# A change to a kernel

A Trainium2 kernel in raw Bass. Each change is traced through the code before it is run; then its result is given, and at the end why.

## The inputs

From the reference program:

~~~python
kernel_name = 'mk_xattn_ffn_d2_seqx_r4_6b503f'
~~~

The reference program's inputs, by name, type and shape:

~~~text
x: float32 [16, 256, 256]
ctx_1024: float32 [16, 256, 256]
mask_SxS2_bk1: bool [256, 256]
L0_xattn_q_w: float32 [256, 256]
L0_xattn_q_b: float32 [256]
L0_xattn_k_w: float32 [256, 256]
L0_xattn_k_b: float32 [256]
L0_xattn_v_w: float32 [256, 256]
L0_xattn_v_b: float32 [256]
L0_xattn_o_w: float32 [256, 256]
L0_xattn_o_b: float32 [256]
L0_ffn_U1: float32 [256, 64]
L0_ffn_V1: float32 [64, 1024]
L0_ffn_b1: float32 [1024]
L0_ffn_U2: float32 [1024, 64]
L0_ffn_V2: float32 [64, 256]
L0_ffn_b2: float32 [256]
L1_xattn_Wq: float32 [256, 256]
L1_xattn_bq: float32 [256]
L1_xattn_Wk: float32 [256, 256]
L1_xattn_bk: float32 [256]
L1_xattn_Wv: float32 [256, 256]
L1_xattn_bv: float32 [256]
L1_xattn_Wo: float32 [256, 256]
L1_xattn_bo: float32 [256]
L1_ffn_clip_x: float32 [1]
L1_ffn_clip_down: float32 [1]
L1_ffn_w_gate: float32 [704, 256]
L1_ffn_w_up: float32 [704, 256]
L1_ffn_w_down: float32 [256, 704]
~~~

## The kernel

This version passes the check below. Parts that the changes do not touch are left out, as marked.

~~~python
from contextlib import ExitStack
import concourse.bass as bass
from concourse import mybir
F32 = mybir.dt.float32
BF16 = mybir.dt.bfloat16
U8 = mybir.dt.uint8
ALU = mybir.AluOpType
ACT = mybir.ActivationFunctionType
AX = mybir.AxisListType
RMAX = bass.bass_isa.ReduceOp.max
P = 128
NB, S, D = 16, 256, 256
NH, HD = 16, 16
TT = S // P
KD = D // P
HH = 8
RANK, FF = 64, 1024
NF = FF // P
INTER = 704
NI = -(-INTER // P)
GROUPS = 8
GT = NB * TT // GROUPS
GN = GT * P
EPS = 1e-5
MASKED = -1e9
QMAX = 127.0
ROUND = 1.5 * 2.0 ** 23
SLOT_PARTS = ((0, 0), (0, 1), (1, 0), (1, 1), (0, 2), (2, 0))
SLOTS = len(SLOT_PARTS)
STACK = SLOTS * HD
ROWS = STACK + 3
LAG = 6
B_MAX, B_EXP, B_CTX, B_TURN = 0, 2, 4, 6
TURNS = [(0, "x_rows", 1, "xn_t_ready", 1, 1), (0, "max_rows_1", -1, "max_rows_ready", 2, 2),
         (1, "ctx_cols_0", -2, "ctx_normed", 4, 2), (2, "ctx_cols_1", -2, "ctx_normed", 4, 4),
# ... lines 36 to 38 left out
JOBS = [job[1] for job in TURNS]
FIRST, LAST = -1, NB + 1
FULL = range(2, NB - 2)
class Batch:
    def __init__(self, pair, k, n=NB):
        self.pair, self.k, self.n = pair, k, n
    def __add__(self, more):
        return Batch(self.pair, self.k + more, self.n)
    @property
    def looped(self):
        return not isinstance(self.pair, int)
    @property
    def exists(self):
        return self.looped or 0 <= self.k < self.n
    @property
    def first(self):
        return not self.looped and self.k == 0
    @property
    def parity(self):
        return self.k % 2
    def times(self, per, plus):
        return self.pair * (2 * per) + (per * self.k + plus)
    def pairs(self, per, plus):
        return self.pair * per + (per * (self.k // 2) + plus)
def turns_before(step, job):
    before = sum(0 <= t + turn[2] < NB for t in range(FIRST, FULL.start if step.looped else step.k) for turn in TURNS)
    if step.looped:
        return step.times(len(TURNS), before - len(TURNS) * FULL.start + JOBS.index(job))
    return before + sum(0 <= step.k + turn[2] < NB for turn in TURNS[:JOBS.index(job)])
def turn_ahead(step, job):
    at = JOBS.index(job)
    for back in range(2, 3 * len(TURNS), 2):
        steps, n = divmod(at - back, len(TURNS))
        _, _, rel, *signal = TURNS[n]
        b = step + (steps + rel)
        if b.exists and (step + steps).k >= FIRST or step.looped:
            return (b, *signal)
    return None
def run_steps(eng, step, first, last):
    for t in range(first, FULL.start):
        step(Batch(0, t))
    with eng.Fori(FULL.start // 2, FULL.stop // 2) as pair:
        step(Batch(pair, 0))
        step(Batch(pair, 1))
    for t in range(FULL.stop, last + 1):
        step(Batch(0, t))
def run_groups(eng, step, first=-1, last=GROUPS):
    for g in range(first, 2):
        step(Batch(0, g, GROUPS))
    with eng.Fori(1, GROUPS // 2 - 1) as pair:
        step(Batch(pair, 0, GROUPS))
        step(Batch(pair, 1, GROUPS))
    for g in range(GROUPS - 2, last + 1):
        step(Batch(0, g, GROUPS))
def run_layers(eng, layer, ffn):
    start, step = layer(0)
    start()
    run_steps(eng, step, FIRST, LAST - 1)
    group_step = ffn()
    group_step(Batch(0, -1, GROUPS))
    step(Batch(0, LAST))
    run_groups(eng, group_step, 0, GROUPS - 3)
    start, step = layer(1)
    start()
    group_step(Batch(0, GROUPS - 2, GROUPS))
    step(Batch(0, FIRST))
    group_step(Batch(0, GROUPS - 1, GROUPS))
    group_step(Batch(0, GROUPS, GROUPS))
    run_steps(eng, step, 0, LAST)
def build(nc, x, ctx_t, mask, mask_t, attn, U1, V1, b1, U2, V2, b2, clip_x, clip_down, w_gate, w_up, w_down, out):
    stack = ExitStack()
    with stack:
        def sb(name, shape, dt, where=stack):
            return where.enter_context(nc.sbuf_tensor(name, shape, dt))
        def sem(name):
            return stack.enter_context(nc.semaphore(name))
        ps = stack.enter_context(nc.psum_tensor("ps", [P, 8, 512], F32))
        def turn(job):
            return ps[:, B_TURN + JOBS.index(job) % 2, :]
# ... lines 118 to 124 left out
        xn_all = sb("xn_all", [P, NB * TT, D], F32)
# ... lines 126 to 129 left out
        w_scale = sb("w_scale", [P, 3, NI], F32)
        wd_row = sb("wd_row", [P, D], F32)
        round_c = sb("round_c", [P, 1], F32)
        clip = sb("clip", [P, 2], F32)
        sig = sb("sig", [P, 2], F32)
        qstats = sb("qstats", [P, TT, 6], F32)
        qmv = sb("qmv", [P, TT, 2], F32)
# ... lines 137 to 139 left out
        def sbe(name, shape, dt):
            return sb(name, shape, dt, early)
# ... lines 142 to 192 left out
        def from_spare(words, width):
            spare_at[0] += words
            return spare[:, spare_at[0] - words:spare_at[0]], width
# ... lines 196 to 200 left out
        early.close()
        h_sb = sb("h_sb", [P, NI, NB * S], F32)
        amax = sb("amax", [P, GROUPS, NI], F32)
        top = sb("top", [P, 2], F32)
        top_all = sb("top_all", [P, 2], F32)
        scale = sb("scale", [P, 2, 2], F32)
        inv = sb("inv", [P, 2], F32)
        gate_up_scale = sb("gate_up_scale", [P, 2, NI], F32)
        xr = sb("xr", [P, 2, GT, D], F32)
        xq = sb("xq", [P, 2, GT, D], BF16)
        xq_t = sb("xq_t", [P, 2, KD, GN], BF16)
        silu = sb("silu", [P, 2, GN], F32)
        hq = sb("hq", [P, 2, NI, GN], BF16)
        down = xr[:, 0, :, :].rearrange("p (h t) d -> p h t d", h=2)
        s = {}
        names = """const_built weights_in mask_in mask_built open_counted bv_spread bv_projected bias_folded
# ... lines 217 to 219 left out
            ffn_weights_in f_stats f_rstd f_xn f_biased f_rows_written f_xn_t f_low1_written f_low1
            f_hidden_written f_hidden f_hidden_used f_low2 f_out_written f_added
            w_raw_in clip_in w_chain w_int_ready w_turn_written w_turn_read sig_ready
            q_stats q_rstd q_xn q_amax q_top q_all inv_ready gate_up_scaled down_scale_ready h_max_cleared xr_rounded xr_clipped xq_ready xq_t_written xq_t_ready
            gate_up_written silu_ready h_ready h_max h_rounded h_clipped hq_ready down_written down_scaled
            y_added out_done""".split()
        for n in names:
            s[n] = sem(n)
# ... lines 228 to 232 left out
        SPLIT_OPS = (5, 4)
        CONST = 9
        block = stack.enter_context(nc.Block())
        def of(L, b, per, plus=0):
            return b.times(per, per * NB * L + plus)
        def of_pair(L, b, per, plus=0):
            return b.pairs(per, per * (NB // 2) * L + plus)
        def turn_of(L, step, job):
            n = turns_before(step, job)
            return n + L * len(TURNS) * NB
        def wait_apart(eng, signal, value):
            if isinstance(value, int):
                eng.wait_ge(signal, value)
                return
            value = eng.snap(value)
            eng.wait_ge(s["mask_in"], 32)
            eng.wait_ge(signal, value)
        def ring(b, m):
            return 2 * b.parity + m
        @block.sync
        def _(sp):
# ... lines 254 to 276 left out
                    def max_rows(b, m):
                        wait_apart(sp, s["max_rows_ready"], of(L, b, 2, m + 1))
                        sp.dma_start(q_stack[STACK:ROWS, ring(b, m), :, :],
                                     nm_rows[0:3 * HH, m, :]).then_inc(max_in[ring(b, m)], 16)
# ... lines 281 to 314 left out
            for g in range(GROUPS):
                sp.wait_ge(s["y_added"], 2 * g + 2)
                nb = GT // TT
                sp.dma_start(out[nb * g:nb * g + nb].rearrange("b (t p) d -> p (b t) d", p=P),
                             x_sb[:, GT * g:GT * g + GT, :]).then_inc(s["out_done"], 16)
            sp.wait_ge(s["out_done"], 16 * GROUPS)
        @block.gpsimd
        def _(pool):
            nc.gpsimd.memset(ident[:, :], 0.0).then_inc(s["const_built"], 1)
            nc.gpsimd.memset(ones_bf[:, :], 1.0).then_inc(s["const_built"], 1)
            nc.gpsimd.memset(ones_f[:, :], 1.0).then_inc(s["const_built"], 1)
            nc.gpsimd.memset(neg_half[:, :], -0.5).then_inc(s["const_built"], 1)
            nc.gpsimd.memset(round_c[:, :], ROUND).then_inc(s["const_built"], 1)
            pool.wait_ge(s["const_built"], 5)
            nc.gpsimd.memset(qk_stack[STACK:P, :, :, 1, :], 1.0).then_inc(s["const_built"], 1)
            pool.wait_ge(s["const_built"], 6)
            nc.gpsimd.memset(v_sb[:, :, :, :, HD:], 1.0).then_inc(s["const_built"], 1)
            pool.wait_ge(s["const_built"], 7)
            nc.gpsimd.affine_select(out=ident[:, :], in_=ident[:, :], compare_op=ALU.not_equal, fill=1.0, base=0,
                                    pattern=[[-1, P]], channel_multiplier=1).then_inc(s["const_built"], 1)
            pool.wait_ge(s["const_built"], 8)
            nc.gpsimd.tensor_copy(ident_bf[:, :], ident[:, :]).then_inc(s["const_built"], 1)
            pool.wait_ge(s["weights_in"], 16 * 16)
            for L in range(2):
                nc.gpsimd.tensor_scalar(bq4[L][:, :], bq[L][:, :], 0.25, 0.0, ALU.mult, ALU.add).then_inc(s["const_built"], 1)
            def layer(L):
                def normalise(b):
                    wait_apart(pool, s["ln_stats"], of(L, b, 4, 4))
                    nc.gpsimd.tensor_scalar(var_eps[:, 0:TT], mean_var[:, 0:TT, 1], 1.0, EPS, ALU.mult, ALU.add)\
                        .then_inc(s["ln_rstd"], 1)
                    pool.wait_ge(s["ln_rstd"], of(L, b, 2, 1))
                    nc.gpsimd.tensor_tensor(rstd[:, 0:TT], var_eps[:, 0:TT], neg_half[:, 0:TT], ALU.pow)\
                        .then_inc(s["ln_rstd"], 1)
                def add_bias(b):
                    pool.wait_ge(s["xn_ready"], of(L, b, TT, TT))
                    tiles = x_sb[:, bass.ds(b.times(TT, 0), TT), :] if b.looped else x_sb[:, TT * b.k:TT * b.k + TT, :]
                    nc.gpsimd.tensor_tensor(tiles, tiles, bo[L][:, :].unsqueeze(1).broadcast_to([P, TT, D]), ALU.add)\
                        .then_inc(s["x_biased"], 1)
# ... lines 353 to 373 left out
                def final_rstd(b):
                    wait_apart(pool, s["q_stats"], b.times(2 * TT, 2 * TT))
                    nc.gpsimd.tensor_scalar(qve[:, :], qmv[:, :, 1], 1.0, EPS, ALU.mult, ALU.add).then_inc(s["q_rstd"], 1)
                    pool.wait_ge(s["q_rstd"], b.times(2, 1))
                    nc.gpsimd.tensor_tensor(qrstd[:, :], qve[:, :], neg_half[:, 0:TT], ALU.pow).then_inc(s["q_rstd"], 1)
                def step(t):
                    if (t + 2).exists:
                        normalise(t + 2)
                    if (t + 1).exists:
                        for m in range(2):
                            split_half(t + 1, m)
                    if L == 1 and (t + -2).exists:
                        final_rstd(t + -2)
                    if (t + 2).exists:
                        add_bias(t + 2)
                def start():
                    normalise(Batch(0, 0))
                    add_bias(Batch(0, 0))
                return start, step
            def ffn():
                def step(g):
                    b = g + 1
                    if not b.exists:
                        return
                    wait_apart(pool, s["f_stats"], b.times(2 * GT, 2 * GT))
                    nc.gpsimd.tensor_scalar(fvar_eps[:, :], fmean_var[:, :, 1], 1.0, EPS, ALU.mult, ALU.add)\
                        .then_inc(s["f_rstd"], 1)
                    pool.wait_ge(s["f_rstd"], b.times(2, 1))
                    nc.gpsimd.tensor_tensor(frstd[:, :], fvar_eps[:, :], neg_half[:, :], ALU.pow).then_inc(s["f_rstd"], 1)
                    pool.wait_ge(s["f_xn"], b.times(GT, GT))
                    tiles = x_sb[:, bass.ds(b.times(GT, 0), GT), :] if b.looped else x_sb[:, GT * b.k:GT * b.k + GT, :]
                    nc.gpsimd.tensor_tensor(tiles, tiles, b2_sb[:, :].unsqueeze(1).broadcast_to([P, GT, D]), ALU.add)\
                        .then_inc(s["f_biased"], 1)
                return step
            def quantised():
                pool.wait_ge(s["q_top"], 1)
                nc.gpsimd.partition_all_reduce(top_all[:, 0:1], top[:, 0:1], P, RMAX).then_inc(s["q_all"], 1)
                def rows(g):
                    b = g + 1
                    if not b.exists:
                        return
                    wait_apart(pool, s["xr_clipped"], b.times(1, 1))
                    if (b + -2).exists:
                        wait_apart(pool, s["xq_t_ready"], b.times(1, -1))
                    nc.gpsimd.tensor_scalar(xq[:, b.parity, :, :], xr[:, b.parity, :, :], 1.0, -ROUND, ALU.mult, ALU.add)\
                        .then_inc(s["xq_ready"], 1)
                run_groups(pool, rows)
                pool.wait_ge(s["q_top"], 2)
                nc.gpsimd.partition_all_reduce(top_all[:, 1:2], top[:, 1:2], P, RMAX).then_inc(s["q_all"], 1)
                for g in range(GROUPS):
                    pool.wait_ge(s["h_clipped"], 2 * g + 2)
                    if g >= 2:
                        pool.wait_ge(s["down_written"], 2 * (g - 1))
                    full = INTER // P
                    nc.gpsimd.tensor_scalar(hq[:, g % 2, 0:full, :], h_sb[:, 0:full, GN * g:GN * g + GN], 1.0, -ROUND,
                                            ALU.mult, ALU.add).then_inc(s["hq_ready"], 1)
                    rest = INTER - full * P
                    nc.gpsimd.tensor_scalar(hq[0:rest, g % 2, full, :], h_sb[0:rest, full, GN * g:GN * g + GN], 1.0, -ROUND,
                                            ALU.mult, ALU.add).then_inc(s["hq_ready"], 1)
            pool.wait_ge(s["open_counted"], 2)
            pool.wait_ge(s["bias_folded"], 2)
            run_layers(pool, layer, ffn)
            quantised()
        @block.scalar
        def _(act):
            full = INTER // P
            rest = INTER - full * P
            def copy_weights(part):
                act.wait_ge(s["w_turn_written"], part + 1)
                if part < 2:
                    for k in range(KD):
# ... lines 445 to 458 left out
                        def wait_turn(job):
                            act.wait_ge(s["turn_written"], turn_of(L, t, job) + 1)
# ... lines 461 to 527 left out
            def quantised():
                act.wait_ge(s["inv_ready"], 1)
                act.wait_ge(s["gate_up_scaled"], 4)
                def rows(g):
                    b = g + 1
                    if b.exists:
                        tiles = xn_all[:, bass.ds(b.times(GT, 0), GT), :] if b.looped else xn_all[:, GT * b.k:GT * b.k + GT, :]
                        nc.scalar.activation(tiles, tiles, ACT.Identity, bias=round_c[:, :], scale=inv[:, 0:1])\
                            .then_inc(s["xr_rounded"], 1)
                    if not g.exists:
                        return
                    for i in range(NI):
                        M = min(P, INTER - i * P)
                        act.wait_ge(s["gate_up_written"], g.times(NI, i + 1))
                        if i >= 2 or not g.first:
                            act.wait_ge(s["h_ready"], g.times(NI, i - 1))
                        nc.scalar.activation(silu[0:M, i % 2, :], ps[0:M, i % 2, :], ACT.Silu,
                                             scale=gate_up_scale[0:M, 0, i:i + 1]).then_inc(s["silu_ready"], 1)
                run_groups(act, rows)
                act.wait_ge(s["inv_ready"], 2)
                full = INTER // P
                rest = INTER - full * P
                for g in range(GROUPS):
                    for t in (h_sb[:, 0:full, GN * g:GN * g + GN], h_sb[0:rest, full, GN * g:GN * g + GN]):
                        M = t.shape[0]
                        nc.scalar.activation(t, t, ACT.Identity, bias=round_c[0:M, :], scale=inv[0:M, 1:2])\
                            .then_inc(s["h_rounded"], 1)
            act.wait_ge(s["clip_in"], 32)
            nc.scalar.activation(sig[:, :], clip[:, :], ACT.Sigmoid).then_inc(s["sig_ready"], 1)
            act.wait_ge(s["const_built"], 11)
            run_layers(act, layer, ffn)
            quantised()
        @block.vector
        def _(dve):
# ... lines 562 to 568 left out
                .then_inc(s["mask_built"], 1)
            dve.wait_ge(s["open_counted"], 1)
            nc.vector.tensor_scalar(open_q[:, :], first_turn[:, 0:S], 1.0, None, ALU.min).then_inc(s["open_counted"], 1)
            dve.wait_ge(s["const_built"], 11)
            for L in range(2):
                nc.vector.tensor_tensor(bv_cols[L][:, :, :], ones_f[:, :].unsqueeze(1).broadcast_to([P, KD, P]),
                                        bv[L][:, :].unsqueeze(2).broadcast_to([P, KD, P]), ALU.mult)\
# ... lines 576 to 581 left out
                def tiles(b, n, of_n):
                    if b.looped:
                        return x_sb[:, bass.ds(b.times(TT, n), of_n), :]
                    return x_sb[:, TT * b.k + n:TT * b.k + n + of_n, :]
                def ln_stats(b):
                    if L == 1 and not b.looped and b.k in (0, TT):
                        dve.wait_ge(s["f_added"], (1, GROUPS)[b.k // TT])
                    if L == 0 and not b.looped and b.k in (0, 1, 2, 3):
                        for n in ((0,), (), (1, 2), (3,))[b.k]:
                            dve.wait_ge(x_in[n], 16)
                    for n in range(TT):
                        nc.vector.bn_stats(stats[:, n, :], tiles(b, n, 1)[:, 0, :]).then_inc(s["ln_stats"], 1)
                def ln_aggregate(b):
                    wait_apart(dve, s["ln_stats"], of(L, b, 4, TT))
                    for n in range(TT):
                        nc.vector.bn_aggr(mean_var[:, n, :], stats[:, n, :]).then_inc(s["ln_stats"], 1)
                def ln_rows(b):
                    dve.wait_ge(s["ln_rstd"], of(L, b, 2, 2))
                    if (b + -1).exists:
                        dve.wait_ge(s["xn_t_ready"], of(L, b, 1))
                    for n in range(TT):
                        nc.vector.tensor_scalar(xn[:, n, :], tiles(b, n, 1)[:, 0, :], mean_var[:, n, 0:1],
                                                rstd[:, n:n + 1], ALU.subtract, ALU.mult).then_inc(s["xn_ready"], 1)
                def step(t):
                    def wait_turn(job):
                        dve.wait_ge(s["turn_written"], turn_of(L, t, job) + 1)
                    def normalise_ctx(b, q):
                        wait_turn(f"ctx_cols_{q}")
                        if (b + -1).exists:
                            dve.wait_ge(s["ctx_nt_ready"], of(L, b, 1))
                        heads = turn(f"ctx_cols_{q}").rearrange("p (h c) -> p h c", h=NH)
                        nc.vector.reciprocal(inv_sum[:, q, :], heads[:, :, HD]).then_inc(s["ctx_normed"], 1)
                        dve.wait_ge(s["ctx_normed"], of(L, b, 2 * TT, 2 * q + 1))
                        nc.vector.tensor_tensor(ctx_n[:, q, :].rearrange("p (h c) -> p h c", h=NH), heads[:, :, 0:HD],
                                                inv_sum[:, q, :].unsqueeze(2).broadcast_to([P, NH, HD]), ALU.mult)\
                            .then_inc(s["ctx_normed"], 1)
# ... lines 618 to 642 left out
                                    nc.vector.bn_stats(qstats[:, n, :], tiles(b, n, 1)[:, 0, :]).then_inc(s["q_stats"], 1)
# ... lines 644 to 676 left out
                def start():
                    for work in (ln_stats, ln_aggregate, ln_rows):
                        work(Batch(0, 0))
                return start, step
            def group_tiles(t, b, n=0, many=GT):
                if b.looped:
                    return t[:, bass.ds(b.times(GT, n), many), :]
                return t[:, GT * b.k + n:GT * b.k + n + many, :]
# ... lines 685 to 687 left out
            def weight_scales():
                dve.wait_ge(s["w_raw_in"], 16 * 5)
                for n, M, a, z in parts:
                    nc.vector.tensor_reduce(w_inv[0:M, n, a:z], raw[n][0:M, a:z, :], AX.X, ALU.max,
                                            apply_absolute_value=True).then_inc(s["w_chain"], 1)
                dve.wait_ge(s["w_chain"], 5)
                for n, M, a, z in parts:
                    nc.vector.tensor_scalar(w_scale[0:M, n, a:z], w_inv[0:M, n, a:z], 1.0 / QMAX, None, ALU.mult)\
                        .then_inc(s["w_chain"], 1)
                dve.wait_ge(s["w_chain"], 10)
                for n, M, a, z in parts:
                    nc.vector.reciprocal(w_inv[0:M, n, a:z], w_scale[0:M, n, a:z]).then_inc(s["w_chain"], 1)
# ... lines 700 to 712 left out
            def ffn():
                def step(g):
# ... lines 715 to 724 left out
                    if b.exists:
# ... lines 726 to 728 left out
                        nc.vector.tensor_tensor(tiles, ps[:, 2:4, :].rearrange("p a (t d) -> p (a t) d", d=D), tiles,
                                                ALU.add).then_inc(s["f_added"], 1)
                    b = g + 1
                    if b.exists:
# ... lines 733 to 735 left out
                        for n in range(GT):
                            nc.vector.tensor_scalar(fxn[:, n, :], group_tiles(x_sb, b, n, 1)[:, 0, :], fmean_var[:, n, 0:1],
                                                    frstd[:, n:n + 1], ALU.subtract, ALU.mult).then_inc(s["f_xn"], 1)
                        dve.wait_ge(s["f_low1_written"], b.times(1, 1))
                        nc.vector.tensor_copy(low1[:, :], ps[0:RANK, 4, :]).then_inc(s["f_low1"], 1)
                    if not g.looped and g.k in (0, 1):
                        (weight_scales, weight_integers)[g.k]()
                    if g.exists:
                        dve.wait_ge(s["f_hidden_used"], g.times(NF, NF))
                        nc.vector.tensor_copy(low2[:, :], ps[0:RANK, 5, :]).then_inc(s["f_low2"], 1)
                return step
            def quantised():
                full = INTER // P
                rest = INTER - full * P
                def act_scale(n, values):
                    nc.vector.tensor_reduce(top[:, n:n + 1], values, AX.X if n == 0 else AX.XY, ALU.max).then_inc(s["q_top"], 1)
                    dve.wait_ge(s["q_all"], n + 1)
                    nc.vector.tensor_scalar(scale[:, n, 0:1], top_all[:, n:n + 1], sig[:, n:n + 1], 1.0 / QMAX, ALU.mult,
                                            ALU.mult).then_inc(s["q_amax"], 1)
                    dve.wait_ge(s["q_amax"], NB + n + 1)
                    nc.vector.reciprocal(inv[:, n:n + 1], scale[:, n, 0:1]).then_inc(s["inv_ready"], 1)
# ... lines 757 to 759 left out
                for n in range(2):
                    nc.vector.tensor_scalar(gate_up_scale[:, n, 0:full], w_scale[:, n, 0:full], scale[:, 0, 0:1], None,
                                            ALU.mult).then_inc(s["gate_up_scaled"], 1)
                    nc.vector.tensor_scalar(gate_up_scale[0:rest, n, full:NI], w_scale[0:rest, n, full:NI],
                                            scale[0:rest, 0, 0:1], None, ALU.mult).then_inc(s["gate_up_scaled"], 1)
                dve.wait_ge(s["gate_up_scaled"], 4)
                nc.vector.memset(amax[:, :, :], 0.0).then_inc(s["h_max_cleared"], 1)
                dve.wait_ge(s["h_max_cleared"], 1)
                def rows(g):
                    b = g + 1
                    def round_rows():
                        dve.wait_ge(s["xr_rounded"], b.times(1, 1))
                        nc.vector.tensor_scalar(xr[:, b.parity, :, :], group_tiles(xn_all, b), ROUND + QMAX, ROUND - QMAX - 1.0, ALU.min, ALU.max)\
                            .then_inc(s["xr_clipped"], 1)
                    def copy_rows():
                        dve.wait_ge(s["xq_t_written"], b.times(1, 1))
                        nc.vector.tensor_copy(xq_t[:, b.parity, :, :], ps[:, 4 + b.parity, :].bitcast(BF16))\
                            .then_inc(s["xq_t_ready"], 1)
                    if not g.exists:
                        if b.exists:
                            round_rows()
                            copy_rows()
                        return
                    for i in range(NI):
                        M = min(P, INTER - i * P)
                        if i == 0 and b.exists:
                            round_rows()
                        dve.wait_ge(s["silu_ready"], g.times(NI, i + 1))
                        h = h_sb[0:M, i, bass.ds(g.times(GN, 0), GN)] if g.looped else h_sb[0:M, i, GN * g.k:GN * g.k + GN]
                        nc.vector.scalar_tensor_tensor(h, ps[0:M, 2 + i % 2, :], gate_up_scale[0:M, 1, i:i + 1],
                                                       silu[0:M, i % 2, :], ALU.mult, ALU.mult).then_inc(s["h_ready"], 1)
                        if i == 4 and b.exists:
                            copy_rows()
                        dve.wait_ge(s["h_ready"], g.times(NI, i + 1))
                        m = (amax[0:M, bass.ds(g.times(1, 0), 1), i] if g.looped else amax[0:M, g.k:g.k + 1, i])
                        nc.vector.tensor_reduce(m, h, AX.X, ALU.max, apply_absolute_value=True).then_inc(s["h_max"], 1)
                run_groups(dve, rows)
                dve.wait_ge(s["h_max"], GROUPS * NI)
                act_scale(1, amax[:, :, :])
                dve.wait_ge(s["w_turn_read"], 3)
                nc.vector.tensor_scalar(wd_row[:, :], wd_row[:, :], scale[:, 1, 0:1], None, ALU.mult)\
                    .then_inc(s["down_scale_ready"], 1)
                dve.wait_ge(s["down_scale_ready"], 1)
                def add_down(g, half):
                    dve.wait_ge(s["down_written"], 2 * g + half + 1)
                    nc.vector.tensor_tensor(down[:, half, :, :], ps[:, 2 * (g % 2) + half, :].rearrange("p (t d) -> p t d", t=2),
                                            wd_row[:, :].unsqueeze(1).broadcast_to([P, 2, D]), ALU.mult)\
                        .then_inc(s["down_scaled"], 1)
                    dve.wait_ge(s["down_scaled"], 2 * g + half + 1)
                    tiles = x_sb[:, GT * g + 2 * half:GT * g + 2 * half + 2, :]
                    nc.vector.tensor_tensor(tiles, down[:, half, :, :], tiles, ALU.add).then_inc(s["y_added"], 1)
                for g in range(GROUPS + 1):
                    if g < GROUPS:
                        for n, t in enumerate((h_sb[:, 0:full, GN * g:GN * g + GN], h_sb[0:rest, full, GN * g:GN * g + GN])):
                            dve.wait_ge(s["h_rounded"], 2 * g + n + 1)
                            nc.vector.tensor_scalar(t, t, ROUND + QMAX, ROUND - QMAX - 1.0, ALU.min, ALU.max)\
                                .then_inc(s["h_clipped"], 1)
                    if g:
                        for half in range(2):
                            add_down(g - 1, half)
            run_layers(dve, layer, ffn)
            quantised()
        @block.tensor
        def _(pe):
            pe.wait_ge(s["const_built"], 11)
            pe.wait_ge(s["mask_built"], 4)
            for k in range(TT):
                last = nc.tensor.matmul(first_turn[:, 0:S], ones_bf[:, :], open_k[:, k, :], start=(k == 0), stop=(k == TT - 1))
# ... lines 828 to 838 left out
                    def take_turn(job):
                        ahead = turn_ahead(t, job)
                        if ahead:
                            b, name, per, which = ahead
                            pe.wait_ge(s[name], of(L, b, per, which))
                    def max_rows(b, m):
                        pe.wait_ge(s["max_split"], of(L, b, 10, 5 * m + 5))
                        take_turn(f"max_rows_{m}")
                        rows = turn(f"max_rows_{m}").bitcast(BF16)
                        for q in range(TT):
                            last = nc.tensor.transpose(rows[0:3 * HH, q * P:q * P + P],
                                                       nm_part[:, m, q, :, :], ident_bf[:, :])
                        last.then_inc(s["turn_written"], 1)
                    def ctx_cols(b, q):
                        pe.wait_ge(s["ctx_copied"], of(L, b, 2, 2))
                        take_turn(f"ctx_cols_{q}")
                        for n in range(4):
                            last = nc.tensor.transpose(turn(f"ctx_cols_{q}")[:, n * P:n * P + P],
                                                       ctx_raw[:, n // 2, n % 2, q * P:q * P + P], ident[:, :])
                        last.then_inc(s["turn_written"], 1)
# ... lines 859 to 967 left out
                    def start():
                        pe.wait_ge(s["x_added"], NB)
                else:
                    def start():
                        pass
# ... lines 973 to 976 left out
                    def low2_product(f):
                        pe.wait_ge(s["f_hidden"], g.times(NF, f + 1))
                        if f == 0 and not g.first:
                            pe.wait_ge(s["f_low2"], g.times(1, 0))
                        nc.tensor.matmul(ps[0:RANK, 5, :], u2_sb[:, f, :], hidden[:, f % 4, :], start=(f == 0),
                                         stop=(f == NF - 1)).then_inc(s["f_hidden_used"], 1)
# ... lines 983 to 1024 left out
            def turn_weights(part):
# ... lines 1026 to 1029 left out
                if part < 2:
                    for k in range(KD):
                        bank = ps[:, B_TURN + k, :].bitcast(BF16)
                        for i in range(NI):
                            M = min(P, INTER - i * P)
                            last = nc.tensor.transpose(bank[:, i * P:i * P + M], w_int[part][0:M, i, k * P:k * P + P],
                                                       ident_bf[0:M, 0:M])
                else:
                    for i in range(NI):
                        M = min(P, INTER - i * P)
# ... lines 1040 to 1047 left out
            def quantised():
                def rows(g):
                    b = g + 1
                    def turn_rows():
                        pe.wait_ge(s["xq_ready"], b.times(1, 1))
                        if (b + -2).exists:
                            pe.wait_ge(s["xq_t_ready"], b.times(1, -1))
                        bank = ps[:, 4 + b.parity, :].bitcast(BF16)
                        for k in range(KD):
                            for n in range(GT):
                                last = nc.tensor.transpose(bank[:, k * GN + n * P:k * GN + n * P + P],
                                                           xq[:, b.parity, n, k * P:k * P + P], ident_bf[:, :])
                        last.then_inc(s["xq_t_written"], 1)
                    if not g.exists:
                        if b.exists:
                            turn_rows()
                        return
                    for i in range(NI):
                        M = min(P, INTER - i * P)
                        if i == 0:
                            pe.wait_ge(s["xq_t_ready"], g.times(1, 1))
                        if i >= 2 or not g.first:
                            pe.wait_ge(s["h_ready"], g.times(NI, i - 1))
                        for n, w in ((0, wg_q), (1, wu_q)):
                            for k in range(KD):
                                last = nc.tensor.matmul(ps[0:M, 2 * n + i % 2, :], w[:, k, i, 0:M], xq_t[:, g.parity, k, :],
                                                        start=(k == 0), stop=(k == KD - 1))
                        last.then_inc(s["gate_up_written"], 1)
                        if i == 3 and b.exists:
                            turn_rows()
                run_groups(pe, rows)
                for g in range(GROUPS):
                    pe.wait_ge(s["hq_ready"], 2 * g + 2)
                    for half in range(2):
                        if g >= 2:
                            pe.wait_ge(s["down_scaled"], 2 * (g - 2) + half + 1)
                        for n in range(2):
                            for i in range(NI):
                                M = min(P, INTER - i * P)
                                at = (2 * half + n) * P
                                last = nc.tensor.matmul(ps[:, 2 * (g % 2) + half, n * D:n * D + D],
                                                        hq[0:M, g % 2, i, at:at + P], wd_q[0:M, i, :],
                                                        start=(i == 0), stop=(i == NI - 1))
                        last.then_inc(s["down_written"], 1)
            run_layers(pe, layer, ffn)
            quantised()
def _rows_by_head(a):
    return a.reshape(a.shape[:-1] + (KD, HH, HD)).swapaxes(-1, -2).reshape(a.shape)
def kernel(**inputs):
# ... lines 1097 to 1123 left out
    ap = {k[3:]: nc.dram_tensor(k, a.shape, mybir.dt.from_np(a.dtype), kind="ExternalInput").ap() for k, a in arrays.items()}
    out = nc.dram_tensor("out", (NB, S, D), F32, kind="ExternalOutput").ap()
# ... lines 1126 to 1131 left out
~~~

## The check

Each version is built for the chip and then run in the instruction-level simulator with its race detector on. The run must end, and the outputs must be finite and agree with the reference within bounds. A version can fail by a data race, a semaphore race, a deadlock, NaN or inf, wrong values, a read of memory that it has not written, or a refusal by the build. The simulator fills memory that was never written with NaN and refuses most reads of bytes that still belong to an earlier tile. The race detector takes semaphore waits and drains, with what follows from them, as order. Queue order serves between TensorE's matmuls and transposes, except in the row-tile case below; on another engine it does not order a compute instruction's write after an earlier compute instruction's read, whatever the distance. It also counts as data races, when nothing orders them, two engines on one PSUM bank and 32-partition quadrant, reads included; two matmuls from different row tiles of one tiling mode into one bank and quadrant; and two Pool instructions in which different Q7 cores both read or both write the same 16 partitions, the cores being counted from each operand's start partition. A wait on an engine's compute instruction covers its earlier compute instructions. Most reads of SBUF or PSUM bytes last written under another tensor's name are refused, padding included.

## Change 1, to the kernel above

~~~diff
--- before.py
+++ after.py
@@ -29,6 +29,9 @@
 SLOTS = len(SLOT_PARTS)
 STACK = SLOTS * HD
 ROWS = STACK + 3
+POOL_TILES = (1, 3)
+DVE_TILES = tuple(i for i in range(NI) if i not in POOL_TILES)
+DEEP = 3
 LAG = 6
 B_MAX, B_EXP, B_CTX, B_TURN = 0, 2, 4, 6
 TURNS = [(0, "x_rows", 1, "xn_t_ready", 1, 1), (0, "max_rows_1", -1, "max_rows_ready", 2, 2),
@@ -130,6 +133,7 @@
         w_scale = sb("w_scale", [P, 3, NI], F32)
         wd_row = sb("wd_row", [P, D], F32)
         round_c = sb("round_c", [P, 1], F32)
+        minus_round = sb("minus_round", [P, 1], F32)
         clip = sb("clip", [P, 2], F32)
         sig = sb("sig", [P, 2], F32)
         qstats = sb("qstats", [P, TT, 6], F32)
@@ -201,6 +205,7 @@
         early.close()
         h_sb = sb("h_sb", [P, NI, NB * S], F32)
         amax = sb("amax", [P, GROUPS, NI], F32)
+        up_sb = sb("up_sb", [P, len(POOL_TILES), GN], F32)
         top = sb("top", [P, 2], F32)
         top_all = sb("top_all", [P, 2], F32)
         scale = sb("scale", [P, 2, 2], F32)
@@ -209,8 +214,9 @@
         xr = sb("xr", [P, 2, GT, D], F32)
         xq = sb("xq", [P, 2, GT, D], BF16)
         xq_t = sb("xq_t", [P, 2, KD, GN], BF16)
-        silu = sb("silu", [P, 2, GN], F32)
-        hq = sb("hq", [P, 2, NI, GN], BF16)
+        silu = sb("silu", [P, DEEP, GN], F32)
+        hq = xn_all[:, :, :].rearrange("p t d -> p (t d)")[:, 0:NI * GN].bitcast(BF16)\
+            .rearrange("p (g i t) -> p g i t", g=2, i=NI)
         down = xr[:, 0, :, :].rearrange("p (h t) d -> p h t d", h=2)
         s = {}
         names = """const_built weights_in mask_in mask_built open_counted bv_spread bv_projected bias_folded
@@ -220,8 +226,8 @@
             ffn_weights_in f_stats f_rstd f_xn f_biased f_rows_written f_xn_t f_low1_written f_low1
             f_hidden_written f_hidden f_hidden_used f_low2 f_out_written f_added
             w_raw_in clip_in w_chain w_int_ready w_turn_written w_turn_read sig_ready
-            q_stats q_rstd q_xn q_amax q_top q_all inv_ready gate_up_scaled down_scale_ready h_max_cleared xr_rounded xr_clipped xq_ready xq_t_written xq_t_ready
-            gate_up_written silu_ready h_ready h_max h_rounded h_clipped hq_ready down_written down_scaled
+            q_stats q_rstd q_xn q_amax q_top q_all inv_ready gate_up_scaled down_scale_ready h_max_cleared up_ready h_multiplied xr_rounded xr_clipped xq_ready xq_t_written xq_t_ready
+            gate_up_written silu_ready h_ready h_max h_rounded h_clipped hq_ready hq_rest_ready down_written down_scaled
             y_added out_done""".split()
         for n in names:
             s[n] = sem(n)
@@ -247,6 +253,12 @@
             value = eng.snap(value)
             eng.wait_ge(s["mask_in"], 32)
             eng.wait_ge(signal, value)
+        def multiplied(g, i, of_pool="h_multiplied"):
+            if i < 0:
+                g, i = g + -1, i + NI
+            if i in POOL_TILES:
+                return s[of_pool], g.times(len(POOL_TILES), POOL_TILES.index(i) + 1)
+            return s["h_ready"], g.times(len(DVE_TILES), DVE_TILES.index(i) + 1)
         def ring(b, m):
             return 2 * b.parity + m
         @block.sync
@@ -325,14 +337,15 @@
             nc.gpsimd.memset(ones_f[:, :], 1.0).then_inc(s["const_built"], 1)
             nc.gpsimd.memset(neg_half[:, :], -0.5).then_inc(s["const_built"], 1)
             nc.gpsimd.memset(round_c[:, :], ROUND).then_inc(s["const_built"], 1)
-            pool.wait_ge(s["const_built"], 5)
+            nc.gpsimd.memset(minus_round[:, :], -ROUND).then_inc(s["const_built"], 1)
+            pool.wait_ge(s["const_built"], 6)
             nc.gpsimd.memset(qk_stack[STACK:P, :, :, 1, :], 1.0).then_inc(s["const_built"], 1)
-            pool.wait_ge(s["const_built"], 6)
+            pool.wait_ge(s["const_built"], 7)
             nc.gpsimd.memset(v_sb[:, :, :, :, HD:], 1.0).then_inc(s["const_built"], 1)
-            pool.wait_ge(s["const_built"], 7)
+            pool.wait_ge(s["const_built"], 8)
             nc.gpsimd.affine_select(out=ident[:, :], in_=ident[:, :], compare_op=ALU.not_equal, fill=1.0, base=0,
                                     pattern=[[-1, P]], channel_multiplier=1).then_inc(s["const_built"], 1)
-            pool.wait_ge(s["const_built"], 8)
+            pool.wait_ge(s["const_built"], 9)
             nc.gpsimd.tensor_copy(ident_bf[:, :], ident[:, :]).then_inc(s["const_built"], 1)
             pool.wait_ge(s["weights_in"], 16 * 16)
             for L in range(2):
@@ -406,17 +419,23 @@
                         .then_inc(s["f_biased"], 1)
                 return step
             def quantised():
+                full = INTER // P
                 pool.wait_ge(s["q_top"], 1)
                 nc.gpsimd.partition_all_reduce(top_all[:, 0:1], top[:, 0:1], P, RMAX).then_inc(s["q_all"], 1)
                 def rows(g):
                     b = g + 1
-                    if not b.exists:
-                        return
-                    wait_apart(pool, s["xr_clipped"], b.times(1, 1))
-                    if (b + -2).exists:
-                        wait_apart(pool, s["xq_t_ready"], b.times(1, -1))
-                    nc.gpsimd.tensor_scalar(xq[:, b.parity, :, :], xr[:, b.parity, :, :], 1.0, -ROUND, ALU.mult, ALU.add)\
-                        .then_inc(s["xq_ready"], 1)
+                    if b.exists:
+                        wait_apart(pool, s["xr_clipped"], b.times(1, 1))
+                        if (b + -2).exists:
+                            wait_apart(pool, s["xq_t_ready"], b.times(1, -1))
+                        nc.gpsimd.tensor_scalar(xq[:, b.parity, :, :], xr[:, b.parity, :, :], 1.0, -ROUND, ALU.mult, ALU.add)\
+                            .then_inc(s["xq_ready"], 1)
+                    if g.exists:
+                        for n, i in enumerate(POOL_TILES):
+                            pool.wait_ge(s["up_ready"], g.times(len(POOL_TILES), n + 1))
+                            h = h_sb[:, i, bass.ds(g.times(GN, 0), GN)] if g.looped else h_sb[:, i, GN * g.k:GN * g.k + GN]
+                            nc.gpsimd.tensor_tensor(h, up_sb[:, n, :], silu[:, i % DEEP, :], ALU.mult)\
+                                .then_inc(s["h_multiplied"], 1)
                 run_groups(pool, rows)
                 pool.wait_ge(s["q_top"], 2)
                 nc.gpsimd.partition_all_reduce(top_all[:, 1:2], top[:, 1:2], P, RMAX).then_inc(s["q_all"], 1)
@@ -424,11 +443,7 @@
                     pool.wait_ge(s["h_clipped"], 2 * g + 2)
                     if g >= 2:
                         pool.wait_ge(s["down_written"], 2 * (g - 1))
-                    full = INTER // P
                     nc.gpsimd.tensor_scalar(hq[:, g % 2, 0:full, :], h_sb[:, 0:full, GN * g:GN * g + GN], 1.0, -ROUND,
-                                            ALU.mult, ALU.add).then_inc(s["hq_ready"], 1)
-                    rest = INTER - full * P
-                    nc.gpsimd.tensor_scalar(hq[0:rest, g % 2, full, :], h_sb[0:rest, full, GN * g:GN * g + GN], 1.0, -ROUND,
                                             ALU.mult, ALU.add).then_inc(s["hq_ready"], 1)
             pool.wait_ge(s["open_counted"], 2)
             pool.wait_ge(s["bias_folded"], 2)
@@ -534,27 +549,50 @@
                         tiles = xn_all[:, bass.ds(b.times(GT, 0), GT), :] if b.looped else xn_all[:, GT * b.k:GT * b.k + GT, :]
                         nc.scalar.activation(tiles, tiles, ACT.Identity, bias=round_c[:, :], scale=inv[:, 0:1])\
                             .then_inc(s["xr_rounded"], 1)
+                    def copy_rows():
+                        act.wait_ge(s["xq_t_written"], b.times(1, 1))
+                        nc.scalar.activation(xq_t[:, b.parity, :, :], ps[:, 2 * DEEP + b.parity, :].bitcast(BF16), ACT.Copy)\
+                            .then_inc(s["xq_t_ready"], 1)
                     if not g.exists:
+                        if b.exists:
+                            copy_rows()
                         return
                     for i in range(NI):
                         M = min(P, INTER - i * P)
+                        if i == 4 and b.exists:
+                            copy_rows()
                         act.wait_ge(s["gate_up_written"], g.times(NI, i + 1))
-                        if i >= 2 or not g.first:
-                            act.wait_ge(s["h_ready"], g.times(NI, i - 1))
-                        nc.scalar.activation(silu[0:M, i % 2, :], ps[0:M, i % 2, :], ACT.Silu,
+                        if i >= DEEP or not g.first:
+                            act.wait_ge(*multiplied(g, i - DEEP))
+                        nc.scalar.activation(silu[0:M, i % DEEP, :], ps[0:M, i % DEEP, :], ACT.Silu,
                                              scale=gate_up_scale[0:M, 0, i:i + 1]).then_inc(s["silu_ready"], 1)
+                        if i in POOL_TILES:
+                            n = POOL_TILES.index(i)
+                            if not g.first:
+                                act.wait_ge(s["h_multiplied"], g.times(len(POOL_TILES), n + 1 - len(POOL_TILES)))
+                            nc.scalar.activation(up_sb[:, n, :], ps[:, DEEP + i % DEEP, :], ACT.Copy,
+                                                 scale=gate_up_scale[:, 1, i:i + 1]).then_inc(s["up_ready"], 1)
                 run_groups(act, rows)
                 act.wait_ge(s["inv_ready"], 2)
                 full = INTER // P
                 rest = INTER - full * P
+                def integers(g):
+                    act.wait_ge(s["h_clipped"], 2 * g + 2)
+                    if g >= 2:
+                        act.wait_ge(s["down_written"], 2 * (g - 1))
+                    nc.scalar.activation(hq[0:rest, g % 2, full, :], h_sb[0:rest, full, GN * g:GN * g + GN], ACT.Identity,
+                                         bias=minus_round[0:rest, :]).then_inc(s["hq_rest_ready"], 1)
                 for g in range(GROUPS):
                     for t in (h_sb[:, 0:full, GN * g:GN * g + GN], h_sb[0:rest, full, GN * g:GN * g + GN]):
                         M = t.shape[0]
                         nc.scalar.activation(t, t, ACT.Identity, bias=round_c[0:M, :], scale=inv[0:M, 1:2])\
                             .then_inc(s["h_rounded"], 1)
+                    if g:
+                        integers(g - 1)
+                integers(GROUPS - 1)
             act.wait_ge(s["clip_in"], 32)
             nc.scalar.activation(sig[:, :], clip[:, :], ACT.Sigmoid).then_inc(s["sig_ready"], 1)
-            act.wait_ge(s["const_built"], 11)
+            act.wait_ge(s["const_built"], 12)
             run_layers(act, layer, ffn)
             quantised()
         @block.vector
@@ -569,7 +607,7 @@
                 .then_inc(s["mask_built"], 1)
             dve.wait_ge(s["open_counted"], 1)
             nc.vector.tensor_scalar(open_q[:, :], first_turn[:, 0:S], 1.0, None, ALU.min).then_inc(s["open_counted"], 1)
-            dve.wait_ge(s["const_built"], 11)
+            dve.wait_ge(s["const_built"], 12)
             for L in range(2):
                 nc.vector.tensor_tensor(bv_cols[L][:, :, :], ones_f[:, :].unsqueeze(1).broadcast_to([P, KD, P]),
                                         bv[L][:, :].unsqueeze(2).broadcast_to([P, KD, P]), ALU.mult)\
@@ -736,10 +774,10 @@
                         for n in range(GT):
                             nc.vector.tensor_scalar(fxn[:, n, :], group_tiles(x_sb, b, n, 1)[:, 0, :], fmean_var[:, n, 0:1],
                                                     frstd[:, n:n + 1], ALU.subtract, ALU.mult).then_inc(s["f_xn"], 1)
+                        if not g.looped and g.k in (0, 1):
+                            (weight_scales, weight_integers)[g.k]()
                         dve.wait_ge(s["f_low1_written"], b.times(1, 1))
                         nc.vector.tensor_copy(low1[:, :], ps[0:RANK, 4, :]).then_inc(s["f_low1"], 1)
-                    if not g.looped and g.k in (0, 1):
-                        (weight_scales, weight_integers)[g.k]()
                     if g.exists:
                         dve.wait_ge(s["f_hidden_used"], g.times(NF, NF))
                         nc.vector.tensor_copy(low2[:, :], ps[0:RANK, 5, :]).then_inc(s["f_low2"], 1)
@@ -771,28 +809,31 @@
                         dve.wait_ge(s["xr_rounded"], b.times(1, 1))
                         nc.vector.tensor_scalar(xr[:, b.parity, :, :], group_tiles(xn_all, b), ROUND + QMAX, ROUND - QMAX - 1.0, ALU.min, ALU.max)\
                             .then_inc(s["xr_clipped"], 1)
-                    def copy_rows():
-                        dve.wait_ge(s["xq_t_written"], b.times(1, 1))
-                        nc.vector.tensor_copy(xq_t[:, b.parity, :, :], ps[:, 4 + b.parity, :].bitcast(BF16))\
-                            .then_inc(s["xq_t_ready"], 1)
                     if not g.exists:
                         if b.exists:
                             round_rows()
-                            copy_rows()
                         return
+                    def hidden_tile(i):
+                        M = min(P, INTER - i * P)
+                        return h_sb[0:M, i, bass.ds(g.times(GN, 0), GN)] if g.looped else h_sb[0:M, i, GN * g.k:GN * g.k + GN]
+                    def largest(i):
+                        M = min(P, INTER - i * P)
+                        dve.wait_ge(*multiplied(g, i))
+                        m = (amax[0:M, bass.ds(g.times(1, 0), 1), i] if g.looped else amax[0:M, g.k:g.k + 1, i])
+                        nc.vector.tensor_reduce(m, hidden_tile(i), AX.X, ALU.max, apply_absolute_value=True)\
+                            .then_inc(s["h_max"], 1)
                     for i in range(NI):
                         M = min(P, INTER - i * P)
                         if i == 0 and b.exists:
                             round_rows()
-                        dve.wait_ge(s["silu_ready"], g.times(NI, i + 1))
-                        h = h_sb[0:M, i, bass.ds(g.times(GN, 0), GN)] if g.looped else h_sb[0:M, i, GN * g.k:GN * g.k + GN]
-                        nc.vector.scalar_tensor_tensor(h, ps[0:M, 2 + i % 2, :], gate_up_scale[0:M, 1, i:i + 1],
-                                                       silu[0:M, i % 2, :], ALU.mult, ALU.mult).then_inc(s["h_ready"], 1)
-                        if i == 4 and b.exists:
-                            copy_rows()
-                        dve.wait_ge(s["h_ready"], g.times(NI, i + 1))
-                        m = (amax[0:M, bass.ds(g.times(1, 0), 1), i] if g.looped else amax[0:M, g.k:g.k + 1, i])
-                        nc.vector.tensor_reduce(m, h, AX.X, ALU.max, apply_absolute_value=True).then_inc(s["h_max"], 1)
+                        if i in DVE_TILES:
+                            dve.wait_ge(s["silu_ready"], g.times(NI, i + 1))
+                            nc.vector.scalar_tensor_tensor(hidden_tile(i), ps[0:M, DEEP + i % DEEP, :],
+                                                           gate_up_scale[0:M, 1, i:i + 1], silu[0:M, i % DEEP, :],
+                                                           ALU.mult, ALU.mult).then_inc(s["h_ready"], 1)
+                            largest(i)
+                            if i - 1 in POOL_TILES:
+                                largest(i - 1)
                 run_groups(dve, rows)
                 dve.wait_ge(s["h_max"], GROUPS * NI)
                 act_scale(1, amax[:, :, :])
@@ -821,7 +862,7 @@
             quantised()
         @block.tensor
         def _(pe):
-            pe.wait_ge(s["const_built"], 11)
+            pe.wait_ge(s["const_built"], 12)
             pe.wait_ge(s["mask_built"], 4)
             for k in range(TT):
                 last = nc.tensor.matmul(first_turn[:, 0:S], ones_bf[:, :], open_k[:, k, :], start=(k == 0), stop=(k == TT - 1))
@@ -1052,7 +1093,7 @@
                         pe.wait_ge(s["xq_ready"], b.times(1, 1))
                         if (b + -2).exists:
                             pe.wait_ge(s["xq_t_ready"], b.times(1, -1))
-                        bank = ps[:, 4 + b.parity, :].bitcast(BF16)
+                        bank = ps[:, 2 * DEEP + b.parity, :].bitcast(BF16)
                         for k in range(KD):
                             for n in range(GT):
                                 last = nc.tensor.transpose(bank[:, k * GN + n * P:k * GN + n * P + P],
@@ -1066,18 +1107,19 @@
                         M = min(P, INTER - i * P)
                         if i == 0:
                             pe.wait_ge(s["xq_t_ready"], g.times(1, 1))
-                        if i >= 2 or not g.first:
-                            pe.wait_ge(s["h_ready"], g.times(NI, i - 1))
+                        if i >= DEEP or not g.first:
+                            pe.wait_ge(*multiplied(g, i - DEEP, "up_ready"))
                         for n, w in ((0, wg_q), (1, wu_q)):
                             for k in range(KD):
-                                last = nc.tensor.matmul(ps[0:M, 2 * n + i % 2, :], w[:, k, i, 0:M], xq_t[:, g.parity, k, :],
+                                last = nc.tensor.matmul(ps[0:M, DEEP * n + i % DEEP, :], w[:, k, i, 0:M], xq_t[:, g.parity, k, :],
                                                         start=(k == 0), stop=(k == KD - 1))
                         last.then_inc(s["gate_up_written"], 1)
                         if i == 3 and b.exists:
                             turn_rows()
                 run_groups(pe, rows)
                 for g in range(GROUPS):
-                    pe.wait_ge(s["hq_ready"], 2 * g + 2)
+                    pe.wait_ge(s["hq_ready"], g + 1)
+                    pe.wait_ge(s["hq_rest_ready"], g + 1)
                     for half in range(2):
                         if g >= 2:
                             pe.wait_ge(s["down_scaled"], 2 * (g - 2) + half + 1)
~~~

### Trace

1. Hunks in order.
- Constants: `POOL_TILES` (1, 3), `DVE_TILES` (0, 2, 4, 5), `DEEP` 3.
- New SBUF `minus_round` [P,1] and `up_sb` [P,2,512] F32. `silu` grows from 2 to 3 slots. `hq` becomes a BF16 view of `xn_all`.
- New semaphores `up_ready`, `h_multiplied`, `hq_rest_ready`; helper `multiplied`.
- Pool: one more memset, so `const_built` ends at 12. Pool multiplies tiles 1 and 3 and writes only the full part of `hq`.
- ACT: copies `xq_t` out of banks 6/7, writes `up_sb`, and writes the 64-row rest of `hq`.
- DVE: waits for 12, weight work moved ahead of the `low1` copy, `copy_rows` removed, maxima reordered.
- PE: waits for 12, transposes into banks 6/7, gate in banks 0-2, up in banks 3-5, two `hq` waits.

2. `const_built`: six memsets give 6; `wait_ge(..., 6)`; qk memset 7; v memset 8; affine_select 9; `tensor_copy` of `ident` waits for 9 and gives 10; two `bq4` give 12. The qk memset starts at partition 96+3=99, so its Q7 core split differs from the others. The waits for 6 and 7 on either side keep it apart from its neighbours. `CONST = 9` stays and its use, if any, is in lines left out. Every printed wait of 11 becomes 12, and ACT's wait of 12 covers `minus_round`.

3. `hq` view: 6·512 = 3072 fp32 words = 12288 bytes; 2·6·512 BF16 = 12288 bytes. `xn_all` has 32·256 = 8192 words, so the view is inside it. Can Pool overwrite rows that DVE still reads? Pool waits `h_clipped` ≥ 2, a DVE increment later than the last `xr_clipped`, and DVE had waited `xr_rounded` for all ACT writes. The ACT rest write also waits `h_clipped`. The bytes keep the tensor name `xn_all`, so no stale-name read arises.

4. `multiplied` by hand. (g=0, tile 0): `h_ready` 1. Tile 1: `h_multiplied` 1. Tile 3: 2. For g=1, i=0: i−3 = −3 becomes g=0, tile 3, value 2. i=1: tile 4 of g=0, `h_ready` 3. i=2: tile 5, `h_ready` 4. For g=4 (pair 2, k 0), i=0: k becomes −1, value 2·4 + (−2+2) = 8, which is the total through group 3. Group 7, tile 5 gives 32 = 8·4. DVE increments `h_ready` four times a group and Pool increments `h_multiplied` twice, so the numbers agree.

5. `silu` slots: NI=6 is a multiple of 3, so slots line up across groups. Slot 1 of tile 1 is overwritten at i=4 after `h_multiplied`; slot 0 of tile 3 at i=0 of the next group after its `h_multiplied`. DVE slots are released by `h_ready`. Closed by `act.wait_ge(*multiplied(g, i - DEEP))`.

6. `up_sb`: at n=0 the wait is `g.times(2, -1)`; g=1 gives 1, which is tile 1 of group 0 multiplied. n=1 gives 2. Both are the previous reader of that slot. Pool reads after `up_ready`, which covers ACT's earlier Silu as well. Tiles 1 and 3 have all 128 rows, and `gate_up_scale[:, 1, i]` was written for columns 0-4 on all rows, behind `gate_up_scaled` ≥ 4.

7. PSUM reuse. PE tile 4 writes banks 1 and 4 after `up_ready` for tile 1; ACT's copy read bank 4 and its earlier Silu read bank 1. PE tile 3 writes banks 0 and 3 after `h_ready` 1; DVE had waited `silu_ready`, so the bank 0 read is complete. Do ACT and DVE meet in a bank? For DVE tiles ACT reads 0-2 and DVE 3-5. For Pool tiles only ACT reads both. The copies use 6/7, touched only by PE and ACT. No collision of the kind the Trainium skill's PSUM page describes.

8. First use of banks 6/7 in `quantised`: PE waits `xq_ready` 1, behind Pool, behind DVE `xr_clipped`, behind ACT `xr_rounded`. All earlier ACT and DVE reads of the turn banks precede those. Reuse: b=2 waits `xq_t_ready` ≥ 1, so group 0's copy is finished.

9. `xq_t[b.parity]` is overwritten on ACT after `xq_t_written`, a PE increment after the matmuls of the group two back. Source [P,1024] BF16 goes to [P,2,512]; the DVE copy had the same pair of shapes and the element counts agree. ScalarE may read BF16 from PSUM, by the skill's PSUM page. Copy with a [P,1] scale is an ordinary ACTIVATE operand.

10. Deadlock in the loop, group g. ACT rounds b first; DVE `round_rows` at i=0; Pool makes `xq` before any multiplication; PE turns rows after i=3; ACT copies at i=4 before Silu 4. PE i=3 needs DVE tile 0; ACT i=3 likewise. DVE after tile 2 waits for Pool tile 1, whose ACT inputs at i=1 need only group g−1. After tile 4 DVE waits for Pool tile 3, which needs ACT i=3 only. No cycle. In the prologue g=−1, ACT rounds, DVE clips, Pool, PE, then ACT copies. At g=7 b=8 does not exist; at g=8 nothing runs.

11. Maxima: DVE order is 0, 2, 1, 4, 3, 5, six a group, total 48 = `GROUPS * NI`. Each waits for its producer. The later ACT rewrite of `h_sb` is behind `inv_ready` 2, hence behind all maxima and Pool writes.

12. Down phase: ACT rounds g, then `integers(g-1)` waits `h_clipped` 2g. DVE at iteration g clips g, then `add_down(g-1)` needs PE, which needs `hq_rest_ready` g from that ACT step. ACT's rounding of g has no wait, so the chain moves. For `hq` slot reuse, g=2 waits `down_written` 2 on both Pool and ACT. PE waits g+1 on both semaphores, each with one increment per group from one engine. Subtracting ROUND by Identity and bias is exact for these integers.

13. `h_sb` bytes were `early` bytes. Pool's first write of tile 1 is behind `up_ready`, `gate_up_written`, `xq_t_ready`, `xq_ready` and `xr_clipped`, so behind ACT, PE and DVE work of both layers. `up_sb` and `silu` on ACT follow the same chain. Later space: +4096 +2048 −12288, a net reduction; the early phase gains only the small `minus_round`.

14. Moved weight work: g=0 and 1 have b=1 and 2, so both calls still happen. `weight_scales` waits `w_raw_in`. Could `weight_integers` wait on something PE does only after `f_low1`? Its body and the PE ffn step are left out, so no cycle is shown. The `low1` copy merely comes later and keeps its wait and count.

15. Forecast: no fault appears on any traced schedule. The riskiest new access is Pool's read of `silu` and `up_sb` against ACT's rewriting, closed by `act.wait_ge(*multiplied(g, i - DEEP))` and the `h_multiplied` wait. What is left is the unseen `weight_integers` body and any hidden use of `CONST`. The version should pass.

Verdict before the run: it passes the check (chance of passing: 82 in 100).

### Result

The version passed the check.

## Why change 1 passed

A near version deadlocked:

~~~text
DeadlockException: Deadlock detected!
simulate(): machine quiescent with 30 timeline(s) still parked — deadlock:
  core 0 I-1306: parked on SemWait { wait: SyncWait { sync_type: semaphore, id: 171, ant_name: Some("h_clipped"), wait_mode: sem_ge_imm, wait_value: Some(2), wait_reg: None }, receive_overhead_ns: 35 }
  core 0 I-2572: parked on SemWait { wait: SyncWait { sync_type: semaphore, id: 164, ant_name: Some("xq_t_written"), wait_mode: sem_ge_imm, wait_value: Some(10), wait_reg: None }, receive_overhead_ns: 8 }
[cut]
~~~

From that version to this one:

~~~diff
--- before.py
+++ after.py
@@ -555,5 +555,6 @@
                             .then_inc(s["xq_t_ready"], 1)
                     if not g.exists:
-                        copy_rows()
+                        if b.exists:
+                            copy_rows()
                         return
                     for i in range(NI):
~~~

ACT took over the `xq_t` copy, and `run_groups` also calls `rows` at g = -1 and g = 8. Neither group exists, but their b differ: 0 exists, 9 does not. The printed version puts `if b.exists:` before `copy_rows()` in the `if not g.exists:` branch, so ACT copies for b = 0 to 7. That is eight copies, one for each increment PE gives `xq_t_written`, since `turn_rows` on PE has the same guard.

The near version calls `copy_rows()` there without the guard. At g = 8 it waits for `b.times(1, 1)` = 9 + 1 = 10. PE raises the semaphore only to 8, so ACT stays parked; the message shows exactly `xq_t_written` with value 10. ACT therefore never reaches the rounding of `h_sb`, DVE gets no `h_rounded`, and `h_clipped` never rises. The other printed wait, `h_clipped` ≥ 2, is likely Pool's for group 0 (2·0 + 2), because ACT is already stopped earlier in its own order. The rule comes from the code: a wait above the total of all increments can never be met.

The slot waits are met too. ACT reuses `silu` only after `act.wait_ge(*multiplied(g, i - DEEP))`, and `up_sb` only after `h_multiplied` counts its previous reader.

On a chip. No chip run of this version is shown, and a pass in the simulator leaves that open.

The trace in hindsight. The forecast was right. Step 10 decided it: it ran the groups at both ends and found that "at g=8 nothing runs", which is the guard the near version lacks. Its account of the middle slips: "whose ACT inputs at i=1 need only group g−1" is false, since ACT also waits for `gate_up_written` at 6g + 2 of the same group; no cycle follows, as PE's tile 1 needs `xq_t_ready` at g + 1 and an earlier group's `h_ready`. Step 2 is false in "starts at partition 96+3=99": `STACK` is 6·16 = 96, and 99 is `ROWS`. Its conclusion stands, because the waits for 6 and 7 separate that memset. Steps 2 and 14 left doubts about hidden uses of `CONST` and the body of `weight_integers`; the pass settles both for the simulator only.

To carry over. When a wait moves to another engine inside a software-pipelined loop, evaluate it at the prologue and epilogue trips and compare its value with the producer's total increments. Check that both sides carry the same existence guard.
